# A change to a kernel

A Trainium2 kernel in raw Bass. Each change is traced through the code before it is run; then its result is given, and at the end why.

## The inputs

From the reference program:

~~~python
kernel_name = 'mk_seq_preln_d1_jaxref_r8_1b1e2f'
_drawn_inputs = setup_inputs
def setup_inputs(seed: int=0):
    np.random.seed(seed)
    _w = jnp.asarray
    def _L0_attn_setup():
        import jax, jax.numpy as jnp
        import numpy as np
        B, T, D = (2, 256, 128)
        H = 16
        HD = D // H
        key = jax.random.key(seed)
        ks = jax.random.split(key, 6)
        s = D ** (-0.5)
        x = jax.random.normal(ks[0], (B, T, D), dtype=jnp.float32)
        Wq = jax.random.normal(ks[1], (D, D), dtype=jnp.float32) * s
        Wk = jax.random.normal(ks[2], (D, D), dtype=jnp.float32) * s
        Wv = jax.random.normal(ks[3], (D, D), dtype=jnp.float32) * s
        Wo = jax.random.normal(ks[4], (D, D), dtype=jnp.float32) * s
        bo = jnp.zeros((D,), dtype=jnp.float32)
        return {'x': x, 'Wq': Wq, 'Wk': Wk, 'Wv': Wv, 'Wo': Wo, 'bo': bo}
    _L0_attn_in = _L0_attn_setup()
    def _L0_ffn_setup():
        import jax, jax.numpy as jnp
        import numpy as np
        TEMPERATURE = 1.0
        TOPK = 2
        key = jax.random.key(seed)
        ks = jax.random.split(key, 6)
        S, B, H, F, E = (256, 4, 128, 512, 8)
        x = jax.random.normal(ks[0], (S, B, H), dtype=jnp.float32)
        gate_w = jax.random.normal(ks[1], (E, H), dtype=jnp.float32) * (1.0 / np.sqrt(H))
        w1 = jax.random.normal(ks[2], (E, H, F), dtype=jnp.float32) * (1.0 / np.sqrt(H))
        b1 = jnp.zeros((E, F), dtype=jnp.float32)
        w2 = jax.random.normal(ks[3], (E, F, H), dtype=jnp.float32) * (1.0 / np.sqrt(F))
        b2 = jnp.zeros((E, H), dtype=jnp.float32)
        return {'x': x, 'gate_w': gate_w, 'w1': w1, 'b1': b1, 'w2': w2, 'b2': b2}
    _L0_ffn_in = _L0_ffn_setup()
    _d = {'L0_attn_x': _L0_attn_in['x'], 'L0_attn_Wq': _L0_attn_in['Wq'], 'L0_attn_Wk': _L0_attn_in['Wk'], 'L0_attn_Wv': _L0_attn_in['Wv'], 'L0_attn_Wo': _L0_attn_in['Wo'], 'L0_attn_bo': _L0_attn_in['bo'], 'L0_ffn_gate_w': _L0_ffn_in['gate_w'], 'L0_ffn_w1': _L0_ffn_in['w1'], 'L0_ffn_b1': _L0_ffn_in['b1'], 'L0_ffn_w2': _L0_ffn_in['w2'], 'L0_ffn_b2': _L0_ffn_in['b2']}
    _x0 = _d['L0_attn_x']
    _d['L0_attn_x'] = jax.random.normal(jax.random.fold_in(jax.random.key(seed), 1), (8, 512, 128), dtype=_x0.dtype)
    del _x0
    return _d
def setup_inputs(seed=0):
    import zlib
    import numpy as np
    out = dict(_drawn_inputs(seed))
    spreads = {'L0_attn_bo': (0.0, 0.1), 'L0_ffn_b1': (0.0, 0.274), 'L0_ffn_b2': (0.0, 0.1)}
    factors = {}
    for name, (base, spread) in spreads.items():
        noise = np.random.default_rng([zlib.crc32(name.encode()), seed]).standard_normal(out[name].shape)
        drawn = base * np.exp(spread * noise) if base else spread * noise
        out[name] = jnp.asarray(drawn.astype(out[name].dtype))
    for name, factor in factors.items():
        out[name] = (out[name] * factor).astype(out[name].dtype)
    return out
~~~

## The kernel

This version passes the check below. Parts that the changes do not touch are left out, as marked.

~~~python
from contextlib import ExitStack
import concourse.bass as bass
from concourse import mybir
F32 = mybir.dt.float32
BF16 = mybir.dt.bfloat16
U32 = mybir.dt.uint32
I32 = mybir.dt.int32
ALU = mybir.AluOpType
ACT = mybir.ActivationFunctionType
AX_X = mybir.AxisListType.X
P = 128
BATCH, T, D = 8, 512, 128
HEADS = 16
HD = D // HEADS
CH = T // P
TILES = BATCH * CH
GROUPS = 4
GH = HEADS // GROUPS
# ... lines 19 to 26 left out
SCALE = float(HD) ** -0.5
EPS = 1e-5
# ... lines 29 to 42 stand in the diff
YROWS = TILES * P * TOPK
# ... lines 44 to 66 stand in the diff
    return len(range(n, end, Y_RING))
RING = 3
# ... lines 69 to 85 left out
def at_least(eng, sem, n):
    if not isinstance(n, int) or n > 0:
        eng.wait_ge(sem, n)
# ... lines 89 to 101 left out
def layer(nc, x, wq, wk, wv, wo, bo, gate_w, w1, b1, w2, b2, out):
    with ExitStack() as ctx:
        def sb(name, shape, dt=F32):
            return ctx.enter_context(nc.sbuf_tensor(name, shape, dt))
        def ps(name, shape):
            return ctx.enter_context(nc.psum_tensor(name, shape, F32))
        def sem(name):
            return ctx.enter_context(nc.semaphore(name))
        def sems(name, n):
            return [sem(f"{name}{i}") for i in range(n)]
        x_all = sb("x_all", [P, TILES, D])
        stats = sb("stats", [P, TILES, 6])
# ... lines 114 to 132 left out
        pad_row = sb("pad_row", [P, XW])
# ... lines 134 to 153 left out
        b1T = sb("b1T", [P, E * FC])
# ... lines 155 to 169 stand in the diff
        rstd2 = sb("rstd2", [P, TILES])
        offset2 = sb("offset2", [P, TILES])
        lg = sb("lg", [P, TILES, E + 1])
        rmax, best2 = sb("rmax", [P, CH]), sb("best2", [P, CH])
        oh = sb("oh", [P, TOPK, CH, E])
        rest, rt, pos = (sb(n, [P, CH, E]) for n in ("rest", "rt", "pos"))
        prod = sb("prod", [P, TOPK, CH, E])
        dstf = sb("dstf", [P, TOPK, CH])
# ... lines 178 to 188 stand in the diff
        packed = sb("packed", [P, ROUNDS])
        turns = sb("turns", [P, ROUNDS], I32)
        token2i = sb("token2i", [P, TILES + 1], I32)
        xs_t = sb("xs_t", [P, ROUND, XW])
# ... lines 193 to 196 left out
        y_t = Os[:, 0, :].rearrange("p (n d) -> p n d", n=Y_RING)
# ... lines 198 to 205 stand in the diff
        psS = ps("psS", [P, RING, 512])
        psT = ps("psT", [P, RING, 512])
        psO = ps("psO", [P, 512])
        psM = ps("psM", [P, 512])
        ps_v = [psO, psM]
        late = psS[:, 1, :]
        banks = [psT[:, 0, :], psT[:, 1, :], psT[:, 2, :], psS[:, 2, :]]
        x_in, w_in, wo_in, gate_in = sems("x_in", BATCH), sem("w_in"), sem("wo_in"), sem("gate_in")
        wperm, consts, const_step = sem("wperm"), sem("consts"), sem("const_step")
        slots_set, rows_cleared = sem("slots_set"), sem("rows_cleared")
        ln = sem("ln")
        var_done, std_done = sem("var_done"), sem("std_done")
        xn_ready, xT_ready, xT_copied = sems("xn_ready", 2), sems("xT_ready", 2), sems("xT_copied", 2)
        qkv_ready, first_parts, q_rest, rests, second_parts, v_copied = (
            sems(n, 2) for n in ("qkv_ready", "first_parts", "q_rest", "rests", "second_parts", "v_copied"))
        qsplit_done, ksplit_done = sems("qsplit_done", 2), sems("ksplit_done", 2)
        q_stored, k_stored = sems("q_stored", 2), sems("k_stored", 2)
# ... lines 223 to 228 left out
        prob_ready, prob_done, masked = sems("prob_ready", RING), sems("prob_done", RING), sem("masked")
        pv_first, pv_done = sem("pv_first"), sem("pv_done")
        heads_copied, headsT_ready, rsum_done, normed = (sem(n) for n in ("heads_copied", "headsT_ready", "rsum_done", "normed"))
        attnT_ready, attnT_copied, o_ready, x2_done = (sem(n) for n in ("attnT_ready", "attnT_copied", "o_ready", "x2_done"))
        gate_padded = sem("gate_padded")
        out_done, pool_turn, sp_turn = sem("out_done"), sem("pool_turn"), sem("sp_turn")
        moe_in, smallT, smallT_copied = sem("moe_in"), sem("smallT"), sem("smallT_copied")
# ... lines 236 to 248 stand in the diff
            sem(n) for n in ("xs_turned", "xsT_copied", "w1_copied", "h_ready", "relu_act", "relu_dve", "y_ready", "y_copied"))
        y_scattered = sems("y_scattered", Y_RING)
        QK_LOADS = 2 * PARTS * 16
        Q_STORES, K_STORES = GROUPS * 16, 16
# ... lines 253 to 263 stand in the diff
        def _(sp):
            x_v = x.rearrange("b (c p) d -> b p c d", p=P)
            sp.dma_start(x_all[:, 0:CH, :], x_v[0]).then_inc(x_in[0], 16)
            for dst, src in ((wq_sb, wq), (wk_sb, wk), (wv_sb, wv)):
                sp.dma_start(dst[:, :], src).then_inc(w_in, 16)
# ... lines 269 to 303 left out
            for u in range(2):
                sp.wait_ge(q_stored[u], Q_STORES * BATCH // 2)
# ... lines 306 to 317 stand in the diff
                             shiftT[:, g % 2, :].unsqueeze(1).to_broadcast([SHIFTS, GH, T])).then_inc(shift_loaded[g], 16)
            def step(b, g, last):
# ... lines 320 to 322 left out
                if g == 0:
                    sp.dma_start(w1_sb[:, bass.ds(b, 1), :].rearrange("p a f -> p (a f)"), w1[b]).then_inc(moe_in, 16)
# ... lines 325 to 331 left out
            load_shift(0, 0)
# ... lines 333 to 350 stand in the diff
                rows = token_y[b * CH * P * TOPK:(b + 1) * CH * P * TOPK, :].rearrange("(t p k) d -> p t (k d)", p=P, k=TOPK)
                sp.dma_start(yg[b].rearrange("p t k d -> p t (k d)"), rows).then_inc(results_loaded[b], 16)
            o_v = out.rearrange("b (c p) d -> b p c d", p=P)
            def store_out(b):
                sp.wait_ge(combined, (b + 1) * CH)
# ... lines 356 to 358 left out
            stored = 0
# ... lines 360 to 373 stand in the diff
            sp.wait_ge(out_done, 16 * BATCH)
        @block.gpsimd
        def _(pool):
# ... lines 377 to 383 left out
            for m in (identf, identb):
                pool.affine_select(out=m[:, :], in_=m[:, :], compare_op=ALU.not_equal, fill=1.0, base=0,
                                   pattern=[[-1, P]], channel_multiplier=1).then_inc(consts, 1)
            pool.affine_select(out=mask_qk[:, :], in_=mask_qk[:, :], compare_op=ALU.is_ge, fill=NEG, base=0,
                               pattern=[[-1, P]], channel_multiplier=1).then_inc(consts, 1)
            for i in range(PARTS):
                pool.affine_select(out=own[:, :], in_=own[:, :], compare_op=ALU.not_equal, fill=1.0,
                                   base=-(SHIFT0 + i * GH), pattern=[[-1, GH]], channel_multiplier=1)\
# ... lines 392 to 396 left out
            pool.memset(Vs[:, :, :, :, :], 0.0).then_inc(const_step, 1)
# ... lines 398 to 403 stand in the diff
            pool.memset(onesb[:, :], 1.0).then_inc(sort_consts, 1)
            pool.memset(ones_e[:, :], 1.0).then_inc(sort_consts, 1)
            pool.wait_ge(const_step, 10)
# ... lines 407 to 415 stand in the diff
                pool.tensor_tensor(kparts[:, u, 2, :], krest[:, u, :], kparts[:, u, 1, :], ALU.subtract)\
# ... lines 417 to 434 left out
            def mask(s, i):
# ... lines 436 to 439 left out
                first = c0 // apart * apart
                square = PT[:, first:first + GH * apart].rearrange("p (h n) -> p h n", h=GH)[:, :, c0 - first:c0 - first + P]
                pool.affine_select(out=square, in_=square, compare_op=ALU.is_ge, fill=0.0, base=0,
                                   pattern=[[0, GH], [1, P]], channel_multiplier=-1).then_inc(masked, 1)
            def split_shift(s, g):
# ... lines 445 to 457 left out
                pool.tensor_tensor(nparts[:, par, :, 2, :], nrest[:, par, :, :], nparts[:, par, :, 1, :], ALU.subtract)\
                    .then_inc(shift_split[par], 1)
            def scatter(b, number):
# ... lines 461 to 476 stand in the diff
                if not (last and g >= 2):
                    split_shift(s + 2, (g + 2) % GROUPS)
# ... lines 479 to 490 stand in the diff
                load_v(0, g)
# ... lines 492 to 498 left out
            def store_y(i):
                pool.wait_ge(y_copied, i + 1)
                pool.indirect_dma_start(
                    out=token_y, out_offset=bass.IndirectOffsetOnAxis(ap=y_row[:, i % (2 * Y_RING):i % (2 * Y_RING) + 1], axis=0),
                    in_=y_t[:, i % Y_RING, :], in_offset=None, bounds_check=YROWS - 1, oob_is_err=False)\
                    .then_inc(y_scattered[i % Y_RING], 16)
# ... lines 505 to 511 stand in the diff
            for g in range(GROUPS // 2):
                act.activation(Ks[96:128, g, :, :], own[96:128, :].unsqueeze(2).to_broadcast([32, GH, T]), ACT.Copy)\
                    .then_inc(slots_set, 1)
            def root(t0, t1, n):
                act.wait_ge(var_done, n)
                act.activation(rstd[:, t0:t1], lnt[:, 3, t0:t1], ACT.Sqrt).then_inc(std_done, 1)
# ... lines 518 to 549 left out
            def exps(s, n):
# ... lines 551 to 567 left out
            def copy_attention(b, bank):
# ... lines 569 to 571 left out
            def copy_rows(b, bank):
# ... lines 573 to 575 left out
            def normalise(b, c):
                t = b * CH + c
# ... lines 578 to 588 stand in the diff
                exps(s, 1)
                if not (first and g == 0):
# ... lines 591 to 623 left out
            act.wait_ge(routed, 1)
# ... lines 625 to 629 left out
            relu(0, expert_of(0, 0))
# ... lines 631 to 637 stand in the diff
                if i + 3 < NSLOTS:
                    copy_xs(i + 3)
# ... lines 640 to 653 stand in the diff
                pe.wait_ge(xn_ready[u], pair + 1)
                at_least(pe, xT_copied[u], pair)
# ... lines 656 to 676 left out
            for u in range(2):
                pe.wait_ge(v_copied[u], BATCH // 2)
# ... lines 679 to 685 stand in the diff
            def scores(s, b, g, a):
                bank, turn = score_turn(s, a)
                at_least(pe, scores_used[bank], turn)
# ... lines 689 to 738 left out
            def project(b, bank):
# ... lines 740 to 749 left out
            def logits(b, bank):
# ... lines 751 to 755 left out
            def count_rows(b, bank):
                pe.wait_ge(picks_done, b + 1)
                pe.matmul(bank[:, 0:CH * E], tri[:, :], picks[:, :, :].rearrange("p c e -> p (c e)"), start=True, stop=False)
                for c in range(CH - 1):
                    later = CH - 1 - c
                    pe.matmul(bank[:, (c + 1) * E:CH * E].rearrange("p (c e) -> p c e", e=E), onesb[:, :],
                              picks[:, c:c + 1, :].to_broadcast([P, later, E]), start=False, stop=(later == 1))
                for c in range(CH):
                    last = pe.matmul(bank[:, CH * E:(CH + 1) * E], onesb[:, :], picks[:, c, :], start=(c == 0), stop=(c == CH - 1))
                last.then_inc(ranks_ready, 1)
# ... lines 766 to 867 left out
            pe.wait_ge(routed, 1)
            turn_xs(0)
            turn_xs(1)
# ... lines 871 to 877 stand in the diff
                contract(i, expert_of(i, i))
# ... lines 879 to 894 stand in the diff
                if i == TAIL["count7"]:
                    pe.wait_ge(logits_kept, BATCH)
                    count_rows(BATCH - 1, late)
        @block.vector
        def _(dve):
            links = [0]
            def link(ins):
                links[0] += 1
                ins.then_inc(ln, 1)
                dve.wait_ge(ln, links[0])
# ... lines 905 to 964 left out
            over_pairs(dve, body)
# ... lines 966 to 972 stand in the diff
            dve.tensor_copy(pad_row[:, TOKEN:BEST], token2i[:, TILES:]).then_inc(tokens_set, 1)
# ... lines 974 to 985 left out
            def norm(s, b, g, bank):
# ... lines 987 to 992 left out
                dst = attn[:, :, g * 32:(g + 1) * 32].rearrange("p j (h d) -> p j h d", h=GH)
# ... lines 994 to 1020 left out
            def refine_roots(b, n, part):
                y = guess2[:, :].bitcast(F32)
                if part == 0:
                    if n == 0:
                        dve.wait_ge(guess_step, (b + 1) * 4)
                    at_least(dve, root_step, (b * 3 + n) * 3)
                    dve.tensor_tensor(square2[:, :], y, y, ALU.mult).then_inc(root_step, 1)
                if part == 1:
                    dve.wait_ge(root_step, (b * 3 + n) * 3 + 1)
                    dve.tensor_tensor(near2[:, :], square2[:, :], half2[:, :], ALU.mult).then_inc(root_step, 1)
                if part == 2:
                    dve.wait_ge(root_step, (b * 3 + n) * 3 + 2)
                    dst = rstd2[:, b * CH:(b + 1) * CH] if n == 2 else y
                    dve.scalar_tensor_tensor(dst, near2[:, :], 1.5, y, ALU.add, ALU.mult).then_inc(root_step, 1)
            def offset_roots(b):
                tiles = slice(b * CH, (b + 1) * CH)
# ... lines 1037 to 1039 left out
            def wide(v, n=E):
                return v.unsqueeze(2).to_broadcast([P, v.shape[1], n])
            def across(v, n=CH):
                return v.unsqueeze(1).to_broadcast([P, n, v.shape[1]])
            def keep_logits(b, bank):
                scores = lg[:, b * CH:(b + 1) * CH, 0:E]
# ... lines 1046 to 1050 left out
            def best_expert(b, part):
                scores, best = lg[:, b * CH:(b + 1) * CH, 0:E], xn2[:, b * CH:(b + 1) * CH, BEST]
# ... lines 1053 to 1060 left out
            def second_expert(b, part):
                scores, second = lg[:, b * CH:(b + 1) * CH, 0:E], lg[:, b * CH:(b + 1) * CH, E]
# ... lines 1063 to 1072 left out
                if part == 3:
                    dve.tensor_tensor(rt[:, :, :], rt[:, :, :], across(back), ALU.mult).then_inc(second_step, 1)
                if part == 4:
                    dve.tensor_reduce(best2[:, :], rt[:, :, :], AX_X, ALU.min).then_inc(second_step, 1)
                if part == 5:
                    dve.tensor_tensor(oh[:, 1, :, :], across(back), wide(best2[:, :]), ALU.is_equal).then_inc(second_step, 1)
                if part == 6:
# ... lines 1080 to 1086 stand in the diff
                dve.wait_ge(ranks_kept, b + 1)
            def place_rows(b, part):
                if part == 0:
                    dve.tensor_tensor(prod[:, :, :, :], oh[:, :, :, :],
                                      pos[:, :, :].unsqueeze(1).to_broadcast([P, TOPK, CH, E]), ALU.mult).then_inc(place_step, 1)
                if part == 1:
                    dve.wait_ge(place_step, b * 2 + 1)
                    dve.tensor_reduce(dstf[:, :, :], prod[:, :, :, :], AX_X, ALU.add).then_inc(place_step, 1)
# ... lines 1095 to 1119 stand in the diff
                words = packed[:, r0:r1]
                link(dve.scalar_tensor_tensor(words, digit[-1], float(E), digit[-2], ALU.mult, ALU.add))
# ... lines 1122 to 1133 stand in the diff
                more = not (last and g >= 2)
                for a in range(NSCORE):
# ... lines 1136 to 1159 left out
                    if g == 2 and not first and a < 5:
                        for n in range(2 * a, min(2 * a + 2, 9)):
# ... lines 1162 to 1171 stand in the diff
                    maxima(s, 0, s, a)
# ... lines 1173 to 1189 left out
            def copy_y(i, e):
                dve.wait_ge(y_ready, i + 1)
                at_least(dve, y_scattered[i % Y_RING], i // Y_RING * 16)
                dve.tensor_tensor(y_t[:, i % Y_RING, :], ps_v[i % 2][:, 0:D], b2_b[:, bass.ts(e, D)], ALU.add).then_inc(y_copied, 1)
            def find_rows(i):
# ... lines 1195 to 1201 stand in the diff
                dve.wait_ge(results_loaded[b], 16)
                xt = x_all[:, t, :]
                dve.scalar_tensor_tensor(xt, yg[b][:, c, 0, :], wgt[:, 0, t:t + 1], xt, ALU.mult, ALU.add).then_inc(best_added, 1)
                dve.wait_ge(best_added, t + 1)
                dve.scalar_tensor_tensor(xt, yg[b][:, c, 1, :], wgt[:, 1, t:t + 1], xt, ALU.mult, ALU.add).then_inc(combined, 1)
            def tail(i):
                b = BATCH - 1
                if i == TAIL["norm"]:
                    norm(STEPS - 1, b, GROUPS - 1, late)
                if i == TAIL["add"]:
                    add_attention(b, late)
                if i == TAIL["positions6"]:
                    positions(b - 1, late)
                if i == TAIL["place6"]:
                    for part in range(3):
                        place_rows(b - 1, part)
                if i == TAIL["stats"]:
                    for c in range(CH):
                        batch_stats(b, c)
                if i == TAIL["roots"]:
                    batch_moments(b)
# ... lines 1223 to 1229 stand in the diff
                    keep_logits(b, late)
                    for part in range(3):
                        best_expert(b, part)
# ... lines 1233 to 1235 left out
                if i == TAIL["positions7"]:
                    positions(b, late)
                if i == TAIL["place7"]:
# ... lines 1239 to 1254 stand in the diff
            find_rows(1)
# ... lines 1256 to 1262 stand in the diff
                copy_y(i, expert_of(i, i))
                if i + 2 < NSLOTS:
# ... lines 1265 to 1289 left out
~~~

## The check

Each version is built for the chip and then run in the instruction-level simulator with its race detector on. The run must end, and the outputs must be finite and agree with the reference within bounds. A version can fail by a data race, a semaphore race, a deadlock, NaN or inf, wrong values, a read of memory that it has not written, or a refusal by the build. The simulator fills memory that was never written with NaN and refuses most reads of bytes that still belong to an earlier tile.

## Change 1, to the kernel above

~~~diff
--- before.py
+++ after.py
@@ -29,14 +29,16 @@
 NEG = -3.0e38
 E, F, TOPK = 8, 512, 2
 FC = F // P
-PHASES = 2
-FIRST = (0, 6)
-PHASE_BATCHES = (6, 2)
-FULL_BLOCKS = tuple(n * T // P for n in PHASE_BATCHES)
-CAP = tuple(n + 1 for n in FULL_BLOCKS)
-EMPTY = tuple(E * n for n in CAP)
-SLOTS = tuple((n * T * TOPK + E * (P - 1)) // P for n in PHASE_BATCHES)
-NSLOTS = sum(SLOTS)
+KNOWN = 5
+SORTED = (KNOWN, 6, BATCH)
+LISTS = len(SORTED)
+FULL_BLOCKS = tuple(n * T // P for n in SORTED)
+CAP = FULL_BLOCKS[-1] + 1
+EMPTY = E * CAP
+SLOT_ENDS = tuple((n * T * TOPK + E * (P - 1)) // P for n in SORTED)
+NSLOTS = SLOT_ENDS[-1]
+FIRST_SLOTS = -(-(KNOWN * T * TOPK - E * (P - 1)) // P)
+SLOTS = (FIRST_SLOTS, NSLOTS - FIRST_SLOTS)
 ROOT_MAGIC = float(0x5F3759DF)
 TOKEN, BEST = D, D + 1
 XW = D + 2
@@ -44,23 +46,19 @@
 ROUND = 4
 AHEAD = 6
 DIGITS = ROUND + 3
-TABLE0 = (0, -(-SLOTS[0] // ROUND) * ROUND)
 ROUNDS0 = (0, (SLOTS[0] - DIGITS) // ROUND + 1)
-ROUNDS = -(-(TABLE0[1] + SLOTS[1]) // ROUND)
+ROUNDS = -(-NSLOTS // ROUND)
 TABLE = ROUNDS * ROUND + DIGITS - ROUND
 Y_RING = 4
-TAIL = dict(count6=0, positions6=1, place6=2, heads=2, norm=3, attention=4, copy_attention=5, project=6, add=7, stats=8,
-            roots=9, refine=10, normalise=11, rows=13, copy_rows=13, logits=14, route7=15, second7=16, count7=17,
-            positions7=18, place7=19, blocks=20, slots=21, experts=22, pack=23, exps=24, weights=26)
-SCATTERS = {slot: number for number, slot in enumerate([*range(4, 28, 3), 28, 30, 33, 35, 38, 40, 43, 45])}
-FILL1 = 30
-RESULTS = SLOTS[0] + 3
-SUMS = SLOTS[0] + 5
-STORES = SLOTS[0] + 11
-def phase_of(b):
-    return int(b >= FIRST[1])
-def table(i):
-    return i if i < SLOTS[0] else TABLE0[1] + i - SLOTS[0]
+TAIL = dict(count6=5, positions6=6, place6=7, heads=0, norm=0, attention=1, copy_attention=2, project=3, add=4, stats=5,
+            roots=6, refine=7, offset=8, normalise=9, rows=11, copy_rows=12, logits=13, route7=14, second7=15, count7=16,
+            positions7=17, place7=18, blocks=18, lists=19, past=20, experts=21, slots=22, pack=23, exps=25, weights=27)
+SCATTERS = {slot: number for number, slot in enumerate([0, 1, 2, 3, 8, 9, 11, 12, 13, 15, 16, 17, *range(19, 27)], 4)}
+CLEARS = {19: (0,), 20: (1,), 21: (2,), 22: (3,), 23: (4,), 24: (5,), 25: (6, 7)}
+SUMS = SLOT_ENDS[0] + 5
+STORES = SUMS + 6
+def late_batch(b):
+    return int(b >= KNOWN)
 def on_ring_of(tasks, bank):
     return len(range(bank, tasks, RING))
 def on_ring(n, end):
@@ -155,15 +153,16 @@
         xn2 = sb("xn2", [P, TILES, XW])
         tri = sb("tri", [P, P], BF16)
         onesb = sb("onesb", [P, P], BF16)
-        NINTS = [E, E, E, E * FULL_BLOCKS[0], E * FULL_BLOCKS[1], SLOTS[0]]
+        NINTS = [E, E, E, E * (CAP - 1), SLOTS[1]]
         INT0 = [sum(NINTS[:i]) for i in range(len(NINTS) + 1)]
         ints = sb("ints", [P, INT0[-1]], I32)
         cst = sb("cst", [P, INT0[-1]])
         back = cst[:, INT0[0]:INT0[1]]
-        base = [cst[:, INT0[1 + p]:INT0[2 + p]] for p in range(PHASES)]
-        starts = [cst[:, INT0[3 + p]:INT0[4 + p]].rearrange("p (e n) -> p e n", e=E) for p in range(PHASES)]
-        slot_no = cst[:, INT0[5]:INT0[6]]
-        ones_e = sb("ones_e", [P, E])
+        base = cst[:, INT0[1]:INT0[2]]
+        region0 = cst[:, INT0[2]:INT0[3]]
+        starts = cst[:, INT0[3]:INT0[4]].rearrange("p (e n) -> p e n", e=E)
+        slot_no = cst[:, INT0[4]:INT0[5]]
+        ones_e = sb("ones_e", [P, LISTS * E])
         mv = sb("mv", [P, TILES, 2])
         var2, half2, square2, near2 = (sb(n, [P, CH]) for n in ("var2", "half2", "square2", "near2"))
         shifted2, guess2 = sb("shifted2", [P, CH], I32), sb("guess2", [P, CH], I32)
@@ -178,11 +177,14 @@
         picks = sb("picks", [P, CH, E], BF16)
         place = sb("place", [P, BATCH, TOPK, CH], I32)
         wgt = sb("wgt", [P, TOPK, TILES])
-        need = sb("need", [P, E, FULL_BLOCKS[0]])
-        nt, ends, gap = (sb(n, [P, E]) for n in ("nt", "ends", "gap"))
-        fill = sb("fill", [P, PHASES, E], I32)
-        past, ahead_of = sb("past", [P, SLOTS[0], E]), sb("ahead_of", [P, SLOTS[0], E])
-        blockf = sb("blockf", [P, SLOTS[0]])
+        need = sb("need", [P, E, CAP - 1])
+        full, full_ends, full_gap, full0 = (sb(n, [P, E]) for n in ("full", "full_ends", "full_gap", "full0"))
+        firsts = sb("firsts", [P, LISTS + 1, E])
+        counts, list_ends, ahead_of = (sb(n, [P, LISTS, E]) for n in ("counts", "list_ends", "ahead_of"))
+        gaps = sb("gaps", [P, LISTS * E])
+        fill = sb("fill", [P, E], I32)
+        past = sb("past", [P, SLOTS[1], LISTS * E])
+        blockf, wrapped, wrapped2 = (sb(n, [P, SLOTS[1]]) for n in ("blockf", "wrapped", "wrapped2"))
         expert = sb("expert", [P, TABLE])
         slot_expert = sb("slot_expert", [P, TABLE])
         block_no = sb("block_no", [P, TABLE], I32)
@@ -198,8 +200,7 @@
         yg = [v_all[:, :, :].rearrange("p t d -> p (t d)")[:, b * CH * TOPK * D:(b + 1) * CH * TOPK * D] for b in range(4)] \
             + [PT[:, b * CH * TOPK * D:(b + 1) * CH * TOPK * D] for b in range(4)]
         yg = [v.rearrange("p (t k d) -> p t k d", t=CH, k=TOPK) for v in yg]
-        xs_dram = [nc.dram_tensor(f"sorted_x{i}", [(EMPTY[i] + 1) * P, XW], F32, kind="Internal").ap()
-                   for i in range(PHASES)]
+        xs_dram = nc.dram_tensor("sorted_x", [(EMPTY + 1) * P, XW], F32, kind="Internal").ap()
         token_y = nc.dram_tensor("token_y", [YROWS, D], F32, kind="Internal").ap()
         q_dram = nc.dram_tensor("q_parts", [BATCH, GROUPS, PARTS, HD * GH, T], BF16, kind="Internal").ap()
         k_dram = nc.dram_tensor("k_parts", [BATCH, PARTS, GROUPS, HD * GH, T], BF16, kind="Internal").ap()
@@ -236,13 +237,13 @@
         pads_set, xs_cleared, filled = sem("pads_set"), sem("xs_cleared"), sem("filled")
         roots_ready, stats_done, moments_done, guess_step, root_step = (
             sem(n) for n in ("roots_ready", "stats_done", "moments_done", "guess_step", "root_step"))
-        best_step, second_step, place_step = sem("best_step"), sem("second_step"), sem("place_step")
+        best_step, second_step, place_step, full_step = (sem(n) for n in ("best_step", "second_step", "place_step", "full_step"))
         iotas, sort_consts, tokens_set = sem("iotas"), sem("sort_consts"), sem("tokens_set")
         xn2_ready, xn2T_ready, xn2T_copied, logits_ready, logits_kept = (
             sem(n) for n in ("xn2_ready", "xn2T_ready", "xn2T_copied", "logits_ready", "logits_kept"))
         picks_done, ranks_ready, ranks_kept, placed, routed, exp_done = (
             sem(n) for n in ("picks_done", "ranks_ready", "ranks_kept", "placed", "routed", "exp_done"))
-        scattered, combined, best_added = sems("scattered", PHASES), sem("combined"), sem("best_added")
+        scattered, combined, best_added = sems("scattered", 2), sem("combined"), sem("best_added")
         results_loaded = sems("results_loaded", BATCH)
         row_found, xs_loaded = sem("row_found"), sems("xs_loaded", ROUND)
         xs_turned, xsT_copied, w1_copied, h_ready, relu_act, relu_dve, y_ready, y_copied = (
@@ -253,11 +254,11 @@
         def expert_reader(eng):
             words = {}
             def expert_of(i, at):
-                k = table(at) // ROUND
+                k = at // ROUND
                 if k not in words:
                     words.clear()
                     words[k] = eng.value_load(turns[0:1, k:k + 1], min_val=0, max_val=E ** DIGITS - 1)
-                return words[k] // E ** (table(i) - k * ROUND) % E
+                return words[k] // E ** (i - k * ROUND) % E
             return expert_of
         block = ctx.enter_context(nc.Block())
         @block.sync
@@ -306,12 +307,11 @@
                 sp.wait_ge(k_stored[u], K_STORES * BATCH // 2)
             sp.wait_ge(pads_set, 1)
             sp.wait_ge(tokens_set, 1)
-            for p in range(PHASES):
-                sp.dma_start(xs_dram[p][EMPTY[p] * P:(EMPTY[p] + 1) * P, :], pad_row[:, :]).then_inc(xs_cleared, 16)
-            def clear_pads(p, e):
-                sp.wait_ge(filled, p + 1)
-                row = sp.value_load(fill[0:1, p, e:e + 1], min_val=0, max_val=EMPTY[p] * P - P)
-                sp.dma_start(xs_dram[p][bass.ds(row, P), :], pad_row[:, :]).then_inc(xs_cleared, 16)
+            sp.dma_start(xs_dram[EMPTY * P:(EMPTY + 1) * P, :], pad_row[:, :]).then_inc(xs_cleared, 16)
+            def clear_pads(e):
+                sp.wait_ge(filled, 1)
+                row = sp.value_load(fill[0:1, e:e + 1], min_val=0, max_val=EMPTY * P - P)
+                sp.dma_start(xs_dram[bass.ds(row, P), :], pad_row[:, :]).then_inc(xs_cleared, 16)
             def load_shift(s, g):
                 sp.wait_ge(shiftT_copied, s + 1)
                 sp.dma_start(Qs[SHIFT0:SHIFT0 + SHIFTS, g, :, :],
@@ -333,18 +333,19 @@
             for b in range(BATCH):
                 for g in range(GROUPS):
                     step(b, g, b == BATCH - 1)
-            for e in range(E):
-                clear_pads(0, e)
             def load(i):
-                p, n = int(i >= SLOTS[0]), i % ROUND
-                if i in (0, SLOTS[0]):
-                    sp.wait_ge(scattered[p], PHASE_BATCHES[p] * CH * TOPK * 16)
-                    sp.wait_ge(xs_cleared, (PHASES + (p + 1) * E) * 16)
-                    sp.wait_ge(routed, p + 1)
+                n = i % ROUND
+                if i == 0:
+                    sp.wait_ge(scattered[0], KNOWN * CH * TOPK * 16)
+                    sp.wait_ge(routed, 1)
+                if i == SLOTS[0]:
+                    sp.wait_ge(scattered[1], (BATCH - KNOWN) * CH * TOPK * 16)
+                    sp.wait_ge(xs_cleared, (1 + E) * 16)
+                    sp.wait_ge(routed, 2)
                 at_least(sp, xs_turned, i - ROUND + 1)
                 at_least(sp, row_found, i - ROUND + 1)
-                block_of = sp.value_load(block_no[0:1, table(i):table(i) + 1], min_val=0, max_val=EMPTY[p])
-                sp.dma_start(xs_t[:, n, :], xs_dram[p][bass.ts(block_of, P), :]).then_inc(xs_loaded[n], 16)
+                block_of = sp.value_load(block_no[0:1, i:i + 1], min_val=0, max_val=EMPTY)
+                sp.dma_start(xs_t[:, n, :], xs_dram[bass.ts(block_of, P), :]).then_inc(xs_loaded[n], 16)
             def results_of(b, end):
                 for n in range(Y_RING):
                     sp.wait_ge(y_scattered[n], on_ring(n, end) * 16)
@@ -360,14 +361,16 @@
             for i in range(NSLOTS):
                 if i + AHEAD < NSLOTS:
                     load(i + AHEAD)
-                if FILL1 <= i < FILL1 + E:
-                    clear_pads(1, i - FILL1)
-                if RESULTS <= i < RESULTS + PHASE_BATCHES[0]:
-                    results_of(i - RESULTS, SLOTS[0])
+                for e in CLEARS.get(i, ()):
+                    clear_pads(e)
+                if 0 <= i - SLOT_ENDS[0] - 3 < SORTED[0]:
+                    results_of(i - SLOT_ENDS[0] - 3, SLOT_ENDS[0])
+                if 0 <= i - SLOT_ENDS[1] - 3 < SORTED[1] - SORTED[0]:
+                    results_of(SORTED[0] + i - SLOT_ENDS[1] - 3, SLOT_ENDS[1])
                 if i >= STORES and (i - STORES) % CH == 0:
                     store_out(stored)
                     stored += 1
-            for b in range(FIRST[1], BATCH):
+            for b in range(SORTED[1], BATCH):
                 results_of(b, NSLOTS)
             for b in range(stored, BATCH):
                 store_out(b)
@@ -398,6 +401,7 @@
             pool.wait_ge(const_step, 8)
             pool.memset(Vs[:, :, :, :, HD:HD + 1], 1.0).then_inc(const_step, 1)
             pool.memset(gateT[:, :], 0.0).then_inc(gate_padded, 1)
+            pool.memset(gaps[:, LISTS * E - 1:], float(EMPTY)).then_inc(sort_consts, 1)
             pool.memset(pad_row[:, 0:D], 0.0).then_inc(pads_set, 1)
             pool.memset(tri[:, :], 0.0).then_inc(const_step, 1)
             pool.memset(expert[:, :], 0.0).then_inc(sort_consts, 1)
@@ -407,9 +411,8 @@
             pool.affine_select(out=tri[:, :], in_=tri[:, :], compare_op=ALU.is_ge, fill=1.0, base=0,
                                pattern=[[-1, P]], channel_multiplier=1).then_inc(sort_consts, 1)
             pool.iota(token2i[:, :], pattern=[[P * TOPK, TILES + 1]], base=0, channel_multiplier=TOPK).then_inc(iotas, 1)
-            for i, (pattern, first) in enumerate([([[1, E]], -E), ([[CAP[0] * P, E]], 0), ([[CAP[1] * P, E]], 0),
-                                                  ([[CAP[0] * P, E], [P, FULL_BLOCKS[0]]], 0),
-                                                  ([[CAP[1] * P, E], [P, FULL_BLOCKS[1]]], 0), ([[1, SLOTS[0]]], 0)]):
+            for i, (pattern, first) in enumerate([([[1, E]], -E), ([[CAP * P, E]], 0), ([[CAP, E]], 0),
+                                                  ([[CAP * P, E], [P, CAP - 1]], 0), ([[1, SLOTS[1]]], 0)]):
                 pool.iota(ints[:, INT0[i]:INT0[i + 1]], pattern=pattern, base=first, channel_multiplier=0).then_inc(iotas, 1)
             def third_k(pair, u):
                 pool.wait_ge(second_parts[u], pair + 1)
@@ -461,16 +464,14 @@
                 c, k = number // TOPK, number % TOPK
                 pool.wait_ge(placed, b + 1)
                 pool.indirect_dma_start(
-                    out=xs_dram[phase_of(b)], out_offset=bass.IndirectOffsetOnAxis(ap=place[:, b, k, c:c + 1], axis=0),
-                    in_=xn2[:, b * CH + c, :], in_offset=None).then_inc(scattered[phase_of(b)], 16)
+                    out=xs_dram, out_offset=bass.IndirectOffsetOnAxis(ap=place[:, b, k, c:c + 1], axis=0),
+                    in_=xn2[:, b * CH + c, :], in_offset=None).then_inc(scattered[late_batch(b)], 16)
             def step(b, g, first, last):
                 s = b * GROUPS + g
                 mask(s, 0)
                 if not (first and g == 0) and not (last and g > 0):
                     pool.wait_ge(pv_done, s)
                     load_v(b + (g + 3) // GROUPS, (g + 3) % GROUPS)
-                if last and g >= 2:
-                    scatter(b - 2, 4 * g - 8)
                 mask(s, 1)
                 mask(s, 3)
                 mask(s, 2)
@@ -479,12 +480,9 @@
                 if g < 2 and b >= 3:
                     scatter(b - 3, 4 + 2 * g)
                     scatter(b - 3, 5 + 2 * g)
-                if g >= 2 and b >= 2 and not last:
+                if g >= 2 and b >= 2:
                     scatter(b - 2, 2 * g - 4)
                     scatter(b - 2, 2 * g - 3)
-                if last and g >= 2:
-                    for number in range(4 * g - 7, 4 * g - 4):
-                        scatter(b - 2, number)
             pool.wait_ge(const_step, 9)
             pool.wait_ge(v_copied[0], 1)
             for g in range(GROUPS):
@@ -505,7 +503,7 @@
             for i in range(NSLOTS):
                 store_y(i)
                 if i in SCATTERS:
-                    scatter(FIRST[1] + SCATTERS[i] // (CH * TOPK), SCATTERS[i] % (CH * TOPK))
+                    scatter(KNOWN + SCATTERS[i] // (CH * TOPK), SCATTERS[i] % (CH * TOPK))
         @block.scalar
         def _(act):
             act.wait_ge(const_step, 7)
@@ -578,11 +576,10 @@
                 act.wait_ge(roots_ready, b + 1)
                 act.activation(xn2[:, t, 0:D], x_all[:, t, :], ACT.Identity, bias=offset2[:, t:t + 1],
                                scale=rstd2[:, t:t + 1]).then_inc(xn2_ready, 1)
-            def exp_logits(p):
-                act.wait_ge(logits_kept, FIRST[p] + PHASE_BATCHES[p])
-                act.wait_ge(picks_done, FIRST[p] + PHASE_BATCHES[p])
-                scores = lg[:, FIRST[p] * CH:(FIRST[p] + PHASE_BATCHES[p]) * CH, :]
-                act.activation(scores, scores, ACT.Exp).then_inc(exp_done, 1)
+            def exp_logits():
+                act.wait_ge(logits_kept, BATCH)
+                act.wait_ge(picks_done, BATCH)
+                act.activation(lg[:, :, :], lg[:, :, :], ACT.Exp).then_inc(exp_done, 1)
             def step(b, g, first, last):
                 s = b * GROUPS + g
                 exps(s, 0)
@@ -631,7 +628,7 @@
             copy_xs(2)
             copy_w1(2, expert_of(2, 0))
             for i in range(NSLOTS):
-                if i == table(i) and table(i) // ROUND == ROUNDS0[1]:
+                if i // ROUND == ROUNDS0[1]:
                     act.wait_ge(routed, 2)
                 if i + 1 < NSLOTS:
                     relu(i + 1, expert_of(i + 1, i))
@@ -640,14 +637,13 @@
                     copy_w1(i + 3, expert_of(i + 3, i))
                 if i == TAIL["copy_attention"]:
                     copy_attention(BATCH - 1, late)
-                if i == TAIL["normalise"]:
-                    for c in range(CH):
-                        normalise(BATCH - 1, c)
+                if 0 <= i - TAIL["normalise"] < 2:
+                    for c in range(2):
+                        normalise(BATCH - 1, 2 * (i - TAIL["normalise"]) + c)
                 if i == TAIL["copy_rows"]:
                     copy_rows(BATCH - 1, late)
                 if i == TAIL["exps"]:
-                    for p in range(PHASES):
-                        exp_logits(p)
+                    exp_logits()
         @block.tensor
         def _(pe):
             def turn_xn(pair, u):
@@ -679,7 +675,7 @@
                 pe.wait_ge(rests[u], BATCH // 2)
             pe.wait_ge(gate_in, 2 * 16)
             pe.wait_ge(wo_in, 2 * 16)
-            pe.wait_ge(sort_consts, 4)
+            pe.wait_ge(sort_consts, 5)
             pe.transpose(psS[:, 0, 0:E], gate_rows[:, :], identf[0:E, 0:E]).then_inc(smallT, 1)
             pe.transpose(psS[:, 0, E:E + E * FC], b1_rows[:, :], identf[0:E * FC, 0:E * FC]).then_inc(smallT, 1)
             pe.wait_ge(smallT_copied, 2)
@@ -871,7 +867,7 @@
             expand(0)
             turn_xs(2)
             for i in range(NSLOTS):
-                if i == table(i) and table(i) // ROUND == ROUNDS0[1]:
+                if i // ROUND == ROUNDS0[1]:
                     pe.wait_ge(routed, 2)
                 if i + 1 < NSLOTS:
                     expand(i + 1)
@@ -879,16 +875,16 @@
                 if i + 3 < NSLOTS:
                     turn_xs(i + 3)
                 if i == TAIL["heads"]:
-                    pe.wait_ge(ranks_kept, BATCH - 1)
                     turn_heads(STEPS - 1, GROUPS - 1, STEPS, late)
                 if i == TAIL["attention"]:
                     turn_attention(BATCH - 1, late)
                 if i == TAIL["project"]:
                     project(BATCH - 1, late)
                 if i == TAIL["count6"]:
+                    pe.wait_ge(x2_done, BATCH)
                     count_rows(BATCH - 2, late)
                 if i == TAIL["rows"]:
-                    pe.wait_ge(x2_done, BATCH)
+                    pe.wait_ge(ranks_kept, BATCH - 1)
                     turn_rows(BATCH - 1, late)
                 if i == TAIL["logits"]:
                     logits(BATCH - 1, late)
@@ -966,7 +962,7 @@
             third_q(BATCH // 2 - 1, 1)
             dve.wait_ge(xb_done, BATCH)
             dve.wait_ge(iotas, 1 + len(NINTS))
-            dve.wait_ge(sort_consts, 4)
+            dve.wait_ge(sort_consts, 5)
             link(dve.tensor_copy(cst[:, :], ints[:, :]))
             dve.tensor_copy(xn2[:, :, TOKEN], token2i[:, 0:TILES])
             dve.memset(pad_row[:, BEST:], 1.0)
@@ -1080,7 +1076,7 @@
                     at_least(dve, ranks_ready, b)
                     dve.tensor_tensor(picks[:, :, :], oh[:, 0, :, :], oh[:, 1, :, :], ALU.add).then_inc(picks_done, 1)
             def positions(b, bank):
-                first = base[phase_of(b)]
+                first = base
                 dve.wait_ge(ranks_ready, b + 1)
                 link(dve.tensor_tensor(pos[:, :, :], bank[:, 0:CH * E].rearrange("p (c e) -> p c e", e=E), across(first), ALU.add))
                 dve.tensor_tensor(first, bank[:, CH * E:(CH + 1) * E], first, ALU.add).then_inc(ranks_kept, 1)
@@ -1095,25 +1091,67 @@
                 if part == 2:
                     dve.wait_ge(place_step, b * 2 + 2)
                     dve.tensor_copy(place[:, b, :, :], dstf[:, :, :]).then_inc(placed, 1)
-            def find_blocks(p):
-                n = FULL_BLOCKS[p]
-                dve.tensor_copy(fill[:, p, :], base[p]).then_inc(filled, 1)
-                link(dve.tensor_tensor(need[:, :, 0:n], wide(base[p], n), starts[p], ALU.is_gt))
-                link(dve.tensor_reduce(nt[:, :], need[:, :, 0:n], AX_X, ALU.add))
-                link(dve.tensor_tensor_scan(ends[:, :], ones_e[:, :], nt[:, :], 0.0, ALU.mult, ALU.add))
-                link(dve.tensor_scalar(gap[:, :], nt[:, :], -1.0, float(CAP[p]), ALU.mult, ALU.add))
-            def find_slots(p):
-                n, t0 = SLOTS[p], TABLE0[p]
-                link(dve.tensor_tensor(past[:, 0:n, :], wide(slot_no[:, 0:n]), across(ends[:, :], n), ALU.is_ge))
-                link(dve.tensor_tensor(ahead_of[:, 0:n, :], past[:, 0:n, :], across(gap[:, :], n), ALU.mult))
-                link(dve.tensor_reduce(blockf[:, 0:n], ahead_of[:, 0:n, :], AX_X, ALU.add))
-                link(dve.tensor_tensor(blockf[:, 0:n], blockf[:, 0:n], slot_no[:, 0:n], ALU.add))
-                link(dve.tensor_scalar(block_no[:, t0:t0 + n], blockf[:, 0:n], float(EMPTY[p]), None, ALU.min))
-            def find_experts(p):
-                n, t0 = SLOTS[p], TABLE0[p]
-                link(dve.tensor_reduce(blockf[:, 0:n], past[:, 0:n, :], AX_X, ALU.add))
-                link(dve.tensor_scalar(expert[:, t0:t0 + n], blockf[:, 0:n], float(E - 1), None, ALU.min))
-                link(dve.tensor_scalar(slot_expert[:, t0:t0 + n], expert[:, t0:t0 + n], float(-E), None, ALU.add))
+            def blocks_of(n, op):
+                return dve.tensor_tensor(need[:, :, 0:n], wide(base, n), starts[:, :, 0:n], op)
+            def known_blocks(part):
+                n = FULL_BLOCKS[0]
+                at_least(dve, full_step, part)
+                if part == 0:
+                    dve.tensor_tensor(need[:, :, 0:n], wide(base, n), starts[:, :, 1:n + 1], ALU.is_ge).then_inc(full_step, 1)
+                if part == 1:
+                    dve.tensor_reduce(full[:, :], need[:, :, 0:n], AX_X, ALU.add).then_inc(full_step, 1)
+                if part == 2:
+                    blocks_of(n, ALU.is_gt).then_inc(full_step, 1)
+                if part == 3:
+                    dve.tensor_reduce(firsts[:, 1, :], need[:, :, 0:n], AX_X, ALU.add).then_inc(full_step, 1)
+            def first_lists():
+                dve.wait_ge(full_step, 4)
+                link(blocks_of(FULL_BLOCKS[1], ALU.is_gt))
+                link(dve.tensor_reduce(firsts[:, 2, :], need[:, :, 0:FULL_BLOCKS[1]], AX_X, ALU.add))
+                link(dve.tensor_scalar(full_gap[:, :], full[:, :], -1.0, float(CAP), ALU.mult, ALU.add))
+                link(dve.tensor_tensor_scan(full_ends[:, :], ones_e[:, 0:E], full[:, :], 0.0, ALU.mult, ALU.add))
+                link(dve.tensor_tensor(full0[:, :], full_ends[:, :], full[:, :], ALU.subtract))
+                link(dve.tensor_scalar(full0[:, :], full0[:, :], float(SLOTS[0]), None, ALU.min))
+                link(dve.scalar_tensor_tensor(firsts[:, 0, :], full_ends[:, :], float(SLOTS[0]), full0[:, :], ALU.min, ALU.subtract))
+                link(dve.tensor_tensor(counts[:, 0:LISTS - 1, :], firsts[:, 1:LISTS, :], firsts[:, 0:LISTS - 1, :], ALU.subtract))
+            def first_slots():
+                n = SLOTS[0]
+                seen = past[:, 0:n, 0:E]
+                link(dve.tensor_tensor(seen, wide(slot_no[:, 0:n]), across(full_ends[:, :], n), ALU.is_ge))
+                link(dve.tensor_reduce(expert[:, 0:n], seen, AX_X, ALU.add))
+                link(dve.tensor_scalar(slot_expert[:, 0:n], expert[:, 0:n], float(-E), None, ALU.add))
+                link(dve.tensor_tensor(seen, seen, across(full_gap[:, :], n), ALU.mult))
+                link(dve.tensor_reduce(blockf[:, 0:n], seen, AX_X, ALU.add))
+                link(dve.tensor_tensor(block_no[:, 0:n], blockf[:, 0:n], slot_no[:, 0:n], ALU.add))
+            def last_blocks():
+                dve.tensor_copy(fill[:, :], base).then_inc(filled, 1)
+                link(blocks_of(FULL_BLOCKS[2], ALU.is_gt))
+                link(dve.tensor_reduce(firsts[:, LISTS, :], need[:, :, 0:FULL_BLOCKS[2]], AX_X, ALU.add))
+            def last_lists():
+                flat = [v[:, :, :].rearrange("p n e -> p (n e)") for v in (counts, list_ends, ahead_of)]
+                link(dve.tensor_tensor(counts[:, LISTS - 1, :], firsts[:, LISTS, :], firsts[:, LISTS - 1, :], ALU.subtract))
+                link(dve.tensor_tensor(ahead_of[:, :, :], firsts[:, 0:LISTS, :], across(region0, LISTS), ALU.add))
+                link(dve.tensor_tensor_scan(flat[1], ones_e[:, :], flat[0], 0.0, ALU.mult, ALU.add))
+                link(dve.tensor_tensor(flat[2], flat[2], flat[0], ALU.add))
+                link(dve.tensor_tensor(flat[2], flat[2], flat[1], ALU.subtract))
+                link(dve.tensor_tensor(gaps[:, 0:LISTS * E - 1], flat[2][:, 1:], flat[2][:, 0:LISTS * E - 1], ALU.subtract))
+            def last_past():
+                ends = list_ends[:, :, :].rearrange("p n e -> p (n e)")
+                link(dve.tensor_tensor(past[:, :, :], wide(slot_no, LISTS * E), across(ends, SLOTS[1]), ALU.is_ge))
+            def last_experts():
+                dst = expert[:, SLOTS[0]:NSLOTS]
+                link(dve.tensor_reduce(blockf[:, :], past[:, :, :], AX_X, ALU.add))
+                link(dve.tensor_scalar(blockf[:, :], blockf[:, :], float(LISTS * E - 1), None, ALU.min))
+                dve.tensor_scalar(wrapped[:, :], blockf[:, :], float(E), float(-E), ALU.is_ge, ALU.mult)
+                link(dve.tensor_scalar(wrapped2[:, :], blockf[:, :], float(2 * E), float(-E), ALU.is_ge, ALU.mult))
+                link(dve.tensor_tensor(wrapped[:, :], wrapped[:, :], wrapped2[:, :], ALU.add))
+                link(dve.tensor_tensor(dst, blockf[:, :], wrapped[:, :], ALU.add))
+                link(dve.tensor_scalar(slot_expert[:, SLOTS[0]:NSLOTS], dst, float(-E), None, ALU.add))
+            def last_slots():
+                link(dve.tensor_tensor(past[:, :, :], past[:, :, :], across(gaps[:, :], SLOTS[1]), ALU.mult))
+                link(dve.tensor_reduce(blockf[:, :], past[:, :, :], AX_X, ALU.add))
+                link(dve.scalar_tensor_tensor(blockf[:, :], blockf[:, :], ahead_of[:, 0, 0:1], slot_no, ALU.add, ALU.add))
+                link(dve.tensor_scalar(block_no[:, SLOTS[0]:NSLOTS], blockf[:, :], float(EMPTY), None, ALU.min))
             def pack_experts(p):
                 r0, r1 = (ROUNDS0 + (ROUNDS,))[p:p + 2]
                 digit = [expert[:, r0 * ROUND + n:(r1 - 1) * ROUND + n + 1:ROUND] for n in range(DIGITS)]
@@ -1122,12 +1160,11 @@
                 for d in reversed(digit[:-2]):
                     link(dve.scalar_tensor_tensor(words, words, float(E), d, ALU.mult, ALU.add))
                 dve.tensor_copy(turns[:, r0:r1], words).then_inc(routed, 1)
-            def weights(p):
-                tiles = slice(FIRST[p] * CH, (FIRST[p] + PHASE_BATCHES[p]) * CH)
-                dve.wait_ge(exp_done, p + 1)
-                link(dve.tensor_reduce(wgt[:, 1, tiles], lg[:, tiles, 0:E], AX_X, ALU.add))
-                link(dve.reciprocal(wgt[:, 0, tiles], wgt[:, 1, tiles]))
-                link(dve.tensor_tensor(wgt[:, 1, tiles], lg[:, tiles, E], wgt[:, 0, tiles], ALU.mult))
+            def weights():
+                dve.wait_ge(exp_done, 1)
+                link(dve.tensor_reduce(wgt[:, 1, :], lg[:, :, 0:E], AX_X, ALU.add))
+                link(dve.reciprocal(wgt[:, 0, :], wgt[:, 1, :]))
+                link(dve.tensor_tensor(wgt[:, 1, :], lg[:, :, E], wgt[:, 0, :], ALU.mult))
             def step(b, g, first, last):
                 s = b * GROUPS + g
                 ahead = (s + 2, b + (g + 2) // GROUPS, (g + 2) % GROUPS)
@@ -1162,10 +1199,11 @@
                             refine_roots(b - 1, n // 3, n % 3)
                     if g == 2 and not first and a == 5:
                         offset_roots(b - 1)
+                    if g == 3 and b == KNOWN + 1 and a < 4:
+                        known_blocks(a)
                 if last and g == 2:
-                    find_blocks(0)
-                    find_slots(0)
-                    find_experts(0)
+                    first_lists()
+                    first_slots()
                     pack_experts(0)
             for s in range(2):
                 for a in range(NSCORE):
@@ -1195,7 +1233,7 @@
                 n = i % ROUND
                 dve.wait_ge(xs_loaded[n], (i // ROUND + 1) * 16)
                 dve.scalar_tensor_tensor(y_row[:, i % (2 * Y_RING):i % (2 * Y_RING) + 1], xs_t[:, n, BEST:XW],
-                                         slot_expert[:, table(i):table(i) + 1], xs_t[:, n, TOKEN:BEST],
+                                         slot_expert[:, i:i + 1], xs_t[:, n, TOKEN:BEST],
                                          ALU.not_equal, ALU.add).then_inc(row_found, 1)
             def combine(t):
                 b, c = t // CH, t % CH
@@ -1223,7 +1261,10 @@
                     for part in range(3):
                         guess_roots(b, part)
                 if i == TAIL["refine"]:
-                    for n in range(9):
+                    for n in range(5):
+                        refine_roots(b, n // 3, n % 3)
+                if i == TAIL["offset"]:
+                    for n in range(5, 9):
                         refine_roots(b, n // 3, n % 3)
                     offset_roots(b)
                 if i == TAIL["route7"]:
@@ -1239,16 +1280,19 @@
                     for part in range(3):
                         place_rows(b, part)
                 if i == TAIL["blocks"]:
-                    find_blocks(1)
+                    last_blocks()
+                if i == TAIL["lists"]:
+                    last_lists()
+                if i == TAIL["past"]:
+                    last_past()
+                if i == TAIL["experts"]:
+                    last_experts()
                 if i == TAIL["slots"]:
-                    find_slots(1)
-                if i == TAIL["experts"]:
-                    find_experts(1)
+                    last_slots()
                 if i == TAIL["pack"]:
                     pack_experts(1)
                 if i == TAIL["weights"]:
-                    for p in range(PHASES):
-                        weights(p)
+                    weights()
             dve.wait_ge(moe_in, (1 + 2 * E) * 16)
             dve.wait_ge(routed, 1)
             find_rows(0)
@@ -1256,7 +1300,7 @@
             relu(0, expert_of(0, 0))
             summed = 0
             for i in range(NSLOTS):
-                if i == table(i) and table(i) // ROUND == ROUNDS0[1]:
+                if i // ROUND == ROUNDS0[1]:
                     dve.wait_ge(routed, 2)
                 if i + 1 < NSLOTS:
                     relu(i + 1, expert_of(i + 1, i))
~~~

### Trace

1. The diff, hunk by hunk.
- Constants: KNOWN=5, SORTED=(5,6,8), FULL_BLOCKS=(20,24,32), CAP=33, EMPTY=264, SLOT_ENDS=(47,55,71), NSLOTS=71, FIRST_SLOTS=ceil(4104/128)=33, SLOTS=(33,38), ROUNDS0=(0,7), ROUNDS=18, TABLE=75. TAIL, SCATTERS, CLEARS, SUMS=52 and STORES=58 are new.
- Buffers: one `base`, `region0`, `starts`, `slot_no`; new `full*`, `firsts`, `counts`, `list_ends`, `gaps`, `wrapped*`; one `xs_dram`.
- Semaphores: `full_step` is added.
- SP: one pad block store, `clear_pads(e)`, and new `load` waits and results schedule.
- Pool: `gaps` memset, iota list, scatter schedule.
- ACT: one `exp_logits`, normalise over two slots.
- PE: `sort_consts` 5, wait on `x2_done` moved to count6, wait on `ranks_kept` moved to rows.
- DVE: block search replaced by `known_blocks`, `first_*` and `last_*`.

2. Constants against shapes. NINTS is 8,8,8,256,38, and the five iotas have those sizes. With token2i that is 6 increments, as `wait_ge(iotas, 1 + len(NINTS))` asks. `sort_consts` gets gaps, expert, onesb, ones_e and tri: 5, matching both changed waits.

3. Can the first 33 slots always be full blocks? Five batches give 5120 rows. At most 8*127=1016 are outside full blocks, so at least 4104/128, hence 33, are full. The slot sum limits are 47, 55 and 71, and 71-33=38 entries cover the rest.

4. Which batches has `base` counted at `known_blocks`? It runs at b=6, g=3. Pool's `scatter(b - 2, ...)` at b=6, g=2 waits `placed` 5, so batch 4 is expected placed by then; batch 5 follows the same pattern one batch later. The old code read `base[0]` for six batches at the last g=2, which agrees. The exact lines placing the calls are left out. Is the update of base complete before part 0, which has no wait of its own? `positions` ends in `dve.wait_ge(ranks_kept, b + 1)`, so yes. Parts 1 to 3 wait on `full_step` 1 to 3, and `first_lists` waits on 4 before overwriting `need`.

5. `known_blocks` arithmetic. Part 0 compares base >= start+128(j+1) through `starts[:, :, 1:n + 1]`, columns 1..20 of 32: floor(count/128). Part 2 with is_gt gives ceil. Both are correct.

6. `first_lists`. `full_ends` is the running sum. `full0` is the start clamped to 33, and `firsts[0]` = min(end,33)-min(start,33), the blocks taken per expert. The counts for lists 0 and 1 are differences. `first_slots` writes into `past[:, 0:33, 0:8]` of [38,24]. For slot s of expert e, block = s + sum over earlier experts of (33-full), which is 33e + s - start. Every s<33 is below the total, so expert<=7.

7. `last_lists`. `ahead_of` becomes F_j - start_j, where F_j is the first block of entry j. `gaps` holds 23 differences, and column 23 is 264 from Pool. Slot s gets F_j - start_j + s, including across entries with zero count, since equal ends are passed together. Past the end, F_23>=231 plus 264 clamps to 264, the pad block. Totals agree.

8. `last_experts`: the first write to `wrapped` is not linked, and its reader comes after the linked `wrapped2`. Is that a same-engine hazard? The Trainium skill describes the VectorE queue as strict FIFO and says one intervening DVE op removes the stale read. The wait on `wrapped2`'s completion stands between. The passing kernel also publishes the earlier `pad_row` memset through the later `tokens_set` increment. Closed. For j=23, -8-8 gives 7.

9. Packing. Pack 0 covers words 0..6 and digits up to column 30, inside 33. At i=27, `expert_of(30, 27)` takes digit 6 of word 6. At i=28 each engine waits `routed` 2, which DVE gives at tail 23. Pack 1 reads columns 28..74; 71..74 hold Pool's zeros. The largest word is 8^7-1, below 2^24.

10. Scatters. Batches 0..4 complete by step 7, g=1: 5*8*16=640, as `load(0)` waits. Batch 5 numbers 0..3 go at step 7, g=2 and 3, and 4..7 at slots 0..3. Batch 6 has eight keys from 8, after place6 at 7. Batch 7 has 19..26, after place7 at 18. `load(33)` at SP i=27 waits 3*8*16=384. DVE and PE can pass slot 26 with loads up to 32 only, so no cycle forms.

11. Clears. `filled` comes at DVE 18; CLEARS at 19..25 name e=0..7 once each. The wait (1+8)*16 is met. The maximum row is 7*4224+4096=33664=EMPTY*P-P. A region holds 4096+128 rows exactly, so a clear touches no neighbour and fills the last partial block.

12. Do early loads race with scatters of batches 5..7, now in the same tensor? Full blocks hold rows below floor(count/128)*128 at five batches; later rows and clears land above. The bytes are disjoint. Would the detector count an indirect write as the whole tensor? The passing kernel already overlaps several scatters in `xs_dram` and overlaps `token_y` stores for late slots with `results_of` reads, so it resolves actual rows.

13. Results. Batches 0..4 load at SP 50..54 after 47 slots, batch 5 at 58 after 55, and 6 and 7 after the loop. All blocks holding known rows end by slot 47. Store 0 at 58 needs combined 4. The combine loop's lines are left out; if it does one tile per slot from SUMS=52, this is met at 55, with store 3 (70) needing tile 15 at 67.

14. The `late` bank chain:
- heads PE 0 to norm DVE 0;
- attention 1, copy 2, project 3, add 4;
- count6 at 5 after `x2_done` 8;
- positions6 at 6;
- rows at 11 after `ranks_kept` 7;
- copy_rows 12, logits 13, keep 14;
- count7 16 after `logits_kept`;
- positions7 17.

Does heads at 0, without its old wait, overwrite something? That wait protected count6's result, now later. Attention score readers finish before the last PV; turn_heads' own lines are left out. DVE's norm at 0 needs PE's heads at 0, which follows contract(0), and contract(0) precedes any norm need. No cycle appears.

15. Roots split 5+4 covers n=0..8, with offset at 8 before normalise at 9 and 10. `second_expert(7)` waits `ranks_ready` 7 from PE 5. `exp_logits` waits for 8 kept and 8 picked, once; `weights` waits `exp_done` 1.

16. Space. past +128 B against the old past and ahead_of together, need +256, scratch roughly +0.7 KiB, tables and constants shrink by a few hundred bytes. Growth is about 1 KiB; no total can be formed. One more semaphore is small.

17. Operands: all new DVE operands are SBUF with starts at partition 0. Integer output from fp32 inputs was already used for `block_no` by tensor_scalar.

18. Forecast: no fault is found. The riskiest new access is the early load from the shared `xs_dram` beside later scatters, closed by the is_ge full-block count and the 33-block lower bound. Remaining doubts are unseen call positions and space. A pass is expected.

Verdict before the run: it passes the check (chance of passing: 83 in 100).

### Result

The version passed the check. It also gave the right result on a Trainium2 chip.

## Why change 1 passed

A near version failed with a data race:

~~~text
PsumBankConflict: PSUM bank conflict (core 0): Activation READ(psS) and the earlier PE WRITE(psS) both use PSUM bank 0, partitions 0-31, and nothing orders them: the earlier instruction is PE instruction #2570 and engine Activation is only synchronized with PE instructions through #2558.
Prior Instruction I-10842 :  PE Matmult out=[dt.float32@psS_set+288:[[1536, 128], [1, 8]]] in=[dt.bfloat16@picks_set+24:[[32, 128], [1, 8]], dt.bfloat16@onesb_set:[[128, 128], [1, 128]]] start_tensor_calc=False stop_tensor_calc=True tile_size=(128, 128) tile_position=(0, 0)  update:S[ranks_ready]++1
[cut]
~~~

From that version to this one:

~~~diff
--- before.py
+++ after.py
@@ -51,8 +51,8 @@
 TABLE = ROUNDS * ROUND + DIGITS - ROUND
 Y_RING = 4
-TAIL = dict(count6=0, positions6=1, place6=2, heads=0, norm=0, attention=1, copy_attention=2, project=3, add=4, stats=5,
+TAIL = dict(count6=5, positions6=6, place6=7, heads=0, norm=0, attention=1, copy_attention=2, project=3, add=4, stats=5,
             roots=6, refine=7, offset=8, normalise=9, rows=11, copy_rows=12, logits=13, route7=14, second7=15, count7=16,
             positions7=17, place7=18, blocks=18, lists=19, past=20, experts=21, slots=22, pack=23, exps=25, weights=27)
-SCATTERS = {slot: number for number, slot in enumerate([0, 1, 2, 3, 4, 5, 7, 8, 10, 11, 13, 14, *range(19, 27)], 4)}
+SCATTERS = {slot: number for number, slot in enumerate([0, 1, 2, 3, 8, 9, 11, 12, 13, 15, 16, 17, *range(19, 27)], 4)}
 CLEARS = {19: (0,), 20: (1,), 21: (2,), 22: (3,), 23: (4,), 24: (5,), 25: (6, 7)}
 SUMS = SLOT_ENDS[0] + 5
@@ -211,5 +211,4 @@
         ps_v = [psO, psM]
         late = psS[:, 1, :]
-        late6 = psS[:, 0, 2 * P:]
         banks = [psT[:, 0, :], psT[:, 1, :], psT[:, 2, :], psS[:, 2, :]]
         x_in, w_in, wo_in, gate_in = sems("x_in", BATCH), sem("w_in"), sem("wo_in"), sem("gate_in")
@@ -883,7 +882,8 @@
                     project(BATCH - 1, late)
                 if i == TAIL["count6"]:
-                    count_rows(BATCH - 2, late6)
+                    pe.wait_ge(x2_done, BATCH)
+                    count_rows(BATCH - 2, late)
                 if i == TAIL["rows"]:
-                    pe.wait_ge(x2_done, BATCH)
+                    pe.wait_ge(ranks_kept, BATCH - 1)
                     turn_rows(BATCH - 1, late)
                 if i == TAIL["logits"]:
@@ -1250,5 +1250,5 @@
                     add_attention(b, late)
                 if i == TAIL["positions6"]:
-                    positions(b - 1, late6)
+                    positions(b - 1, late)
                 if i == TAIL["place6"]:
                     for part in range(3):
~~~

The easiest break is where batch 6's row count goes in PSUM. In this version PE does it at slot 5, in the bank `late = psS[:, 1, :]`, behind `pe.wait_ge(x2_done, BATCH)`, so batch 7's projected attention has been added before `count_rows(BATCH - 2, late)` overwrites that bank. The next writer, `turn_rows(BATCH - 1, late)`, waits `pe.wait_ge(ranks_kept, BATCH - 1)`, which `positions` gives after reading the counts.

The near version counted at slot 0 into `late6 = psS[:, 0, 2 * P:]`, in bank 0. The message names that write: `psS_set+288` is 256 + 32, the column `CH * E` of the slice, and `update:S[ranks_ready]++1` marks the last matmul of `count_rows`. Activation read bank 0 while synchronized with PE only through #2558, before #2570. Which Activation instruction read is cut off; likely it belongs to the expert slots, whose lines are left out.

The rule comes from the message and from the Trainium skill's PSUM page: TensorE and ScalarE must not touch one bank and quadrant together, disjoint columns included. Free columns in bank 0 were therefore no protection. Putting the count back in `late` removes this conflict.

The trace in hindsight. The forecast was right. Step 14 decided it: it follows `late` from heads to positions7 and names both moved waits. It did not ask why the count stays out of another psS bank, which is what the near run tests; step 18 ranks the shared `xs_dram` first instead. Recounted: 4104/128 rounds up to 33 blocks, the slot ends are 47, 55 and 71, and 7*4224+4096 is 33664. Steps 4, 13 and 14 rested partly on left-out lines (call positions, the combine loop, `turn_heads`), and step 12 on a guess about how the detector sees indirect writes. The result settles those doubts and step 16's space for the simulator and build; the separate chip run gave the right result.

To carry over. When a change moves a PSUM result to another time or another part of a bank, list every engine that touches that whole bank in the same span and find the wait ordering each; disjoint columns do not count.
